# A change to a kernel

A Trainium2 kernel in raw Bass. Each change is traced through the code before it is run; then its result is given, and at the end why.

## The inputs

The reference program's inputs, by name, type and shape:

~~~text
x: float32 [12500, 256]
src: int32 [200000]
dst: int32 [200000]
L0_gnn_W: float32 [256, 512]
L0_gnn_b: float32 [256]
L0_ffn_router_w: float32 [8, 256]
L0_ffn_w1: float32 [8, 256, 256]
L0_ffn_b1: float32 [8, 256]
L0_ffn_w2: float32 [8, 256, 256]
L0_ffn_b2: float32 [8, 256]
~~~

## The kernel

This version passes the check below. Parts that the changes do not touch are left out, as marked.

~~~python
import concourse.bass as bass
from concourse import mybir
from concourse.alu_op_type import AluOpType as ALU
from contextlib import ExitStack
P = 128
N = 12500
D = 256
E = 8
EDGES = 200000
T = (N + P - 1) // P
TAIL = N - (T - 1) * P
NP = T * P
CH = 125
NCH = EDGES // CH
# ... lines 15 to 21 stand in the diff
KEY = 16384
B = 7
NB = T // B
XT = 256
RB = 14
R = 1 << RB
assert R >= NP + XT
NT = (2 * NP + E * (XT - 1)) // XT + 1
DUMMY = NT - 2 * NP // XT
ROWS = E * R + DUMMY * XT
SCALE = 64.0
EPS = 1e-5
class Count:
    def __init__(self, eng, sem):
        self.eng, self.sem, self.base, self.n = eng, sem, 0, 0
    def start(self, base):
        self.base, self.n = base, 0
    def done(self, instruction):
        instruction.then_inc(self.sem, 1)
        self.n += 1
# ... lines 42 to 53 stand in the diff
    ctx = ExitStack()
    with ctx:
        def sb(name, shape, dt):
            return ctx.enter_context(nc.sbuf_tensor(name, shape, dt))
        def sem(name):
            return ctx.enter_context(nc.semaphore(name))
        xs = sb("xs", [P, T, D], f32)
# ... lines 61 to 68 left out
        mv = sb("mv", [P, T, 2], f32)
        rstd = sb("rstd", [P, T], f32)
        nmr = sb("nmr", [P, T], f32)
# ... lines 72 to 78 stand in the diff
        cid = sb("cid", [P, T], i32)
        nid = sb("nid", [P, T], f32)
        gat = sb("gat", [P, T], i32)
        slots = sb("slots", [P, 2, T], i32)
# ... lines 83 to 89 stand in the diff
                self.at = 0
            def take(self, shape, dt):
                n = SIZE[dt]
                for s in shape[1:]:
                    n *= s
                a = arena[0:shape[0], self.at:self.at + n].bitcast(dt)
                self.at += (n + 31) // 32 * 32
                assert self.at <= arena_bytes, self.at
                names = "abcd"[:len(shape) - 1]
                if len(names) > 1:
                    a = a.rearrange(f"p ({' '.join(names)}) -> p {' '.join(names)}",
                                    **{k: s for k, s in zip(names, shape[1:])})
                return a
        one = Arena()
# ... lines 104 to 115 stand in the diff
        xl = one.take([P, 2, D], f16)
        pb = one.take([P, 2, D], f32)
        sf = one.take([P, 2, D], f32)
        wst = one.take([P, 2, D], f32)
        onesh = one.take([P, P], f16)
# ... lines 121 to 135 stand in the diff
        wmi = two.take([P, B], i32)
        wabs = two.take([P, B], f32)
        cst = two.take([P, 2, B], i32)
        three = Arena()
        pg = three.take([P, 2, B, D], f32)
# ... lines 141 to 168 stand in the diff
        h32 = four.take([P, 2, 2, XT], f32)
# ... lines 170 to 191 stand in the diff
        s_wst = sem("s_wst")
        w_prep = sem("w_prep")
        zeroed, iota_ready, consts_ready = sem("zeroed"), sem("iota_ready"), sem("consts_ready")
        pool_done, vec_done = sem("pool_done"), sem("vec_done")
        passed, turn = sem("passed"), sem("turn")
        std_ready, ln_ready, var_ready = sem("std_ready"), sem("ln_ready"), sem("var_ready")
        onehots_ready, onehots_used, last_ready, last_taken = (sem("onehots_ready"), sem("onehots_used"),
                                                               sem("last_ready"), sem("last_taken"))
        xn_ready, xt_ready, xh_ready, xl_ready = sem("xn_ready"), sem("xt_ready"), sem("xh_ready"), sem("xl_ready")
        g_ready, self_added, agg_copied, self_copied = (sem("g_ready"), sem("self_added"), sem("agg_copied"),
                                                        sem("self_copied"))
# ... lines 203 to 209 stand in the diff
        pidx_ready = sem("pidx_ready")
        pg_full = [sem("pg_full0"), sem("pg_full1")]
        pg_used = sem("pg_used")
        t_ready, tt_ready, ttc_ready, lg_ready = sem("t_ready"), sem("tt_ready"), sem("ttc_ready"), sem("lg_ready")
        tparts_ready = sem("tparts_ready")
        ldiff_ready, lexp_ready, msk_ready, pos_ready, sidx_ready = (sem("ldiff_ready"), sem("lexp_ready"),
# ... lines 216 to 223 stand in the diff
                             "y_ready", "y_taken"))
        y_stored = [sem("y_stored0"), sem("y_stored1")]
        experts_done, yidx_ready = sem("experts_done"), sem("yidx_ready")
# ... lines 227 to 233 left out
        def _(sp):
            sp.dma_start(srcs, src_cols).then_inc(s_src, 16)
            sp.dma_start(bgs[:, :], bg.rearrange("(a d) -> a d", a=1).broadcast_to([P, D])).then_inc(s_small, 16)
            sp.dma_start(wgf, wg).then_inc(s_wg, 16)
            for c in range(len(s_x)):
                n = x_chunk if c < len(s_x) - 1 else x_chunk - 1
                sp.dma_start(xs[:, c * x_chunk:c * x_chunk + n, :], tokens(x, c * x_chunk, n)).then_inc(s_x[c], 16)
            sp.wait_ge(zeroed, 1)
            sp.dma_start(xs[0:TAIL, T - 1, :], x[(T - 1) * P:N, :]).then_inc(s_x[-1], 16)
            sp.dma_start(rws[:, :, :].rearrange("p a e -> p (a e)"), rw).then_inc(s_small, 16)
# ... lines 244 to 249 stand in the diff
                sp.dma_start(brow[n:n + 1, :], bpart[:, n, :]).then_inc(s_brows, 16)
            def load_weight(w, e, u, k):
                if u >= 1:
                    sp.wait_ge(w_prep, u)
                sp.dma_start(wst, w[e, :, :].rearrange("(c k) f -> k c f", k=P)).then_inc(s_wst, 16)
            def store_agg(i):
                for k in range(2):
                    sp.wait_ge(agg_copied, 2 * i + k + 1)
                    sp.dma_start(agg_rows[ds((2 * i + k) * P, P), :], pb[:, k, :]).then_inc(agg_stored[k], 16)
            for u in range(2 * E):
                load_weight(w1 if u < E else w2, u % E, u, u % 2)
# ... lines 261 to 271 stand in the diff
                             tok_rows[ds(row, XT), :].rearrange("(h p) d -> p h d", p=P)).then_inc(xd_full[k], 16)
            def store_tile(j, k):
                sp.wait_ge(y_taken, j + 1)
# ... lines 275 to 278 left out
            for j in range(2):
                sp.wait_ge(xt4_ready, j + 1)
                load_tile(j + 2, j)
            with sp.Fori(0, NT // 2 - 2) as i:
                for k in range(2):
                    sp.wait_ge(xt4_ready, 2 * i + k + 3)
# ... lines 285 to 288 left out
            for k in range(2):
                sp.wait_ge(y_stored[k], 16 * (NT // 2))
            sp.sem_inc(experts_done, 1)
            with sp.Fori(0, NB - 1) as b:
                sp.wait_ge(out_ready, b + 1)
                sp.dma_start(tokens(out, b * B, B), xs[:, ds(b * B, B), :]).then_inc(s_out, 16)
            sp.wait_ge(out_ready, NB)
            sp.dma_start(tokens(out, (NB - 1) * B, B - 1), xs[:, (NB - 1) * B:T - 1, :]).then_inc(s_out, 16)
            sp.dma_start(out[(T - 1) * P:N, :], xs[0:TAIL, T - 1, :]).then_inc(s_out, 16)
            sp.wait_ge(s_out, 16 * (NB + 1))
        @block.gpsimd
        def _(pool):
            did = Count(pool, pool_done)
            gp = nc.gpsimd
            gp.iota(iota, [[1, P], [0, 2]], 0, 0, allow_small_or_imprecise_dtypes=True).then_inc(iota_ready, 1)
# ... lines 304 to 319 stand in the diff
            def prepare_weight(ws, e, u, k):
                pool.wait_ge(s_wst, 16 * (u + 1))
                did.done(gp.tensor_scalar(wst, wst, SCALE, None, ALU.mult))
                did.settle()
# ... lines 324 to 342 stand in the diff
                for s in range(B):
                    gp.indirect_dma_start(er[:, k, s, :], None, edge_rows,
                                          bass.IndirectOffsetOnAxis(cst[:, k, s:s + 1], 0)).then_inc(er_full[k], 16)
            with pool.Fori(0, NB // 2) as i:
# ... lines 347 to 366 stand in the diff
            def gather_agg(b, k):
                pool.wait_ge(pidx_ready, b + 1)
                pool.sem_inc(turn, 1)
                for s in range(B):
                    gp.indirect_dma_start(pg[:, k, s, :], None, agg_rows,
                                          bass.IndirectOffsetOnAxis(pidx[:, k, s:s + 1], 0)).then_inc(pg_full[k], 16)
            def scatter_tokens(b, k):
                pool.wait_ge(sidx_ready, b + 1)
                pool.sem_inc(turn, 1)
                for s in range(B):
                    for r in range(2):
                        gp.indirect_dma_start(tok_rows, bass.IndirectOffsetOnAxis(sidx[:, k, r, s:s + 1], 0),
                                              thl[:, k, s, :], None).then_inc(scattered[k], 16)
# ... lines 380 to 383 left out
                gather_agg(2 * i + 2, 0)
                scatter_tokens(2 * i + 1, 1)
# ... lines 386 to 402 stand in the diff
                pool.sem_inc(turn, 1)
                for s in range(B):
# ... lines 405 to 412 left out
        def _(act):
            sc = nc.scalar
            act.wait_ge(var_ready, 1)
            act.wait_ge(iota_ready, 2 + GC)
            sc.activation(rstd[:, :], mv[:, :, 1], ACT.Sqrt, bias=eps[:, :]).then_inc(std_ready, 1)
            act.wait_ge(ln_ready, 1)
            act.wait_ge(s_brows, 48)
            def node_pair(i, first):
                for k in range(2):
                    t = 2 * i + k
                    sc.activation(xn[:, k, :], xs[:, ds(t, 1), :].rearrange("p a d -> p (a d)"), ACT.Identity,
                                  bias=nmr[:, ds(t, 1)], scale=rstd[:, ds(t, 1)]).then_inc(xn_ready, 1)
# ... lines 425 to 430 stand in the diff
                        act.wait_ge(agg_stored[k], 16 * i)
                    sc.activation(pb[:, k, :], bank[5 + k][:, 0:D], ACT.Copy,
                                  scale=1.0 / SCALE).then_inc(agg_copied, 1)
                    if not first:
# ... lines 435 to 443 stand in the diff
                              bias=eps[:, :]).then_inc(std_ready, 1)
                act.wait_ge(ln_ready, b + 2)
                for s in range(B):
                    t = b * B + s
                    sc.activation(t32[:, s, :], xs[:, ds(t, 1), :].rearrange("p a d -> p (a d)"), ACT.Identity,
                                  bias=nmr[:, ds(t, 1)], scale=rstd[:, ds(t, 1)]).then_inc(t_ready, 1)
                for s in range(B):
                    act.wait_ge(tt_ready, b * B + s + 1)
                    sc.activation(tT[:, s % 2, :], bank[s % 2][:, 0:D], ACT.Copy).then_inc(ttc_ready, 1)
                act.wait_ge(ldiff_ready, b + 1)
                sc.activation(lex, lg, ACT.Exp).then_inc(lexp_ready, 1)
# ... lines 455 to 457 left out
            act.wait_ge(tab_ready, 1)
# ... lines 459 to 485 left out
        def _(pe):
            mm = nc.tensor.matmul
            pe.wait_ge(consts_ready, 7)
            def group_of_chunks(g, k, first):
                pe.wait_ge(onehots_ready, g + 1)
                if not first:
                    pe.wait_ge(last_taken, g)
                for c in range(GC):
                    last = mm(bank[4][:, 0:TP], oh_lo[:, k, c // 2, :, c % 2], oh_hi[:, c // 2, :, c % 2],
                              start=(c == 0), stop=(c == GC - 1))
                last.then_inc(onehots_used, 1)
            def node_linear(i, k, first):
                pe.wait_ge(xh_ready, 2 * i + k + 1)
                pe.wait_ge(xl_ready, 2 * i + k + 1)
# ... lines 500 to 509 left out
                mm(bank[5 + k][:, 0:D], onesh, brow, start=False, stop=True).then_inc(g_ready, 1)
            def node_pair(i, first):
# ... lines 512 to 537 stand in the diff
                        pe.wait_ge(t_ready, b * B + s + 1)
                        if not (first and s < 2):
# ... lines 540 to 564 left out
            pe.wait_ge(tab_ready, 1)
            pe.wait_ge(w_prep, 2 * E)
            def tile_in(i, k, j, first):
# ... lines 568 to 571 left out
                for w in range(2):
                    flip = bank[k + 6 * w][:, :].bitcast(f16)
                    for c in range(2):
                        for h in range(2):
                            at = c * XT + h * P
                            last = nc.tensor.transpose(flip[:, at:at + P],
                                                       xd[:, k, h, w * D + c * P:w * D + (c + 1) * P], identh[:, :])
# ... lines 579 to 586 stand in the diff
                    pe.wait_ge(gelu_ready, j - 1)
                for f in range(2):
                    n = 0
                    for c in range(2):
                        for w, a in ((0, 0), (0, 1), (1, 0)):
                            last = mm(bank[2 + k][:, f * XT:(f + 1) * XT],
                                      w1s[:, w, ds(e, 1), c, f * P:(f + 1) * P].rearrange("p a f -> p (a f)"),
# ... lines 594 to 629 stand in the diff
            did = Count(dve, vec_done)
            def step(instruction):
                did.done(instruction)
                did.settle()
# ... lines 634 to 647 left out
            dve.sem_inc(bparts_ready, 1)
            dve.wait_ge(s_wg, 16)
            did.done(ve.tensor_scalar(wgf, wgf, SCALE, None, ALU.mult))
            did.settle()
            did.done(ve.tensor_copy(wgs[:, 0, :, :].rearrange("p a b -> p (a b)"), wgf))
# ... lines 653 to 659 stand in the diff
                did.settle()
                dve.sem_inc(passed, 1)
                for s in range(B):
# ... lines 663 to 681 stand in the diff
                return table[:, ds(g * GC, GC)].rearrange("p (c q) -> p c q", q=2).unsqueeze(2)
            def low_onehots(g, k, first):
# ... lines 684 to 687 left out
            def high_onehots(g, first):
                if not first:
                    dve.wait_ge(onehots_ready, g)
                did.done(ve.tensor_tensor(oh_1, iota[0:CH, 0:H1, :].unsqueeze(1).broadcast_to([CH, GC // 2, H1, 2]),
                                          pairs(hi1, g).broadcast_to([CH, GC // 2, H1, 2]), ALU.is_equal))
                did.done(ve.tensor_tensor(oh_2, iota[0:CH, 0:H2, :].unsqueeze(1).broadcast_to([CH, GC // 2, H2, 2]),
                                          pairs(hi2, g).broadcast_to([CH, GC // 2, H2, 2]), ALU.is_equal))
                did.settle()
                did.done(ve.tensor_tensor(oh_1, oh_1, weigh, ALU.mult))
                did.settle()
                if not first:
                    dve.wait_ge(onehots_used, g)
                for a in range(H1):
                    last = ve.tensor_tensor(oh_hi[:, :, a * H2:(a + 1) * H2, :], oh_2,
                                            oh_1[:, :, a:a + 1, :].broadcast_to([CH, GC // 2, H2, 2]), ALU.mult)
# ... lines 703 to 745 stand in the diff
            def give_chunks(b, k):
                ve.tensor_copy(cst[:, k, :], cid[:, ds(b * B, B)]).then_inc(cid_ready, 1)
            def edge_batch(b, k, i, ahead):
# ... lines 749 to 757 left out
                step(ve.tensor_reduce(wm, eeq, AX.X, ALU.max))
                did.done(ve.tensor_copy(wmi, wm))
                did.done(ve.tensor_scalar(wabs, wm, 0.0, float(NP), ALU.is_equal, ALU.mult))
# ... lines 761 to 767 stand in the diff
            with dve.Fori(0, NB // 2 - 1) as i:
                for k in range(2):
                    did.start(before2 + (2 * i + k) * (PER2 - 1))
                    edge_batch(2 * i + k, k, i, True)
            for k in range(2):
                did.start(before2 + (NB - 2 + k) * (PER2 - 1))
                edge_batch(NB - 2 + k, k, NB // 2 - 1, False)
# ... lines 775 to 781 stand in the diff
                dve.sem_inc(pidx_ready, 1)
            def token_batch(b, k, i, first, ahead):
# ... lines 784 to 792 left out
                dve.sem_inc(passed, 1)
                layer_statistics(b)
                did.settle()
                dve.sem_inc(var_ready, 1)
                dve.wait_ge(std_ready, b + 2)
# ... lines 798 to 847 left out
                dve.sem_inc(sidx_ready, 1)
# ... lines 849 to 859 left out
                    token_batch(2 * i + k, k, i, False, True)
            did.start(start3 + (NB - 2) * PER3)
# ... lines 862 to 870 stand in the diff
            step(ve.tensor_copy(ntf, nt8))
# ... lines 872 to 888 stand in the diff
            step(ve.tensor_scalar(tab[:, 0, :], tej, float(E - 1), None, ALU.min))
            dve.sem_inc(tab_ready, 1)
            step(ve.tensor_tensor(start, cnt[:, :], base8[:, :], ALU.subtract))
            step(ve.tensor_scalar(start, start, float(XT), None, ALU.mult))
            row = slots[:, :, :].rearrange("p r t -> p (r t)")
            step(ve.tensor_scalar(which, row, RB, None, ALU.logical_shift_right))
# ... lines 895 to 901 stand in the diff
            end4 = did.base + did.n
            def take_tokens(j, k, first):
# ... lines 904 to 906 left out
                ve.tensor_copy(xT[:, k, 1, :, :].rearrange("p a b -> p (a b)"),
                               bank[6 + k][:, :].bitcast(f16)[:, 0:2 * XT]).then_inc(xt4_lo, 1)
            def split_hidden(j, k, first):
# ... lines 910 to 912 left out
                ve.tensor_copy(hh[:, k, :, :], h32[:, k, :, :]).then_inc(hh_ready, 1)
                dve.wait_ge(hh_ready, j + 1)
                ve.tensor_tensor(hl[:, k, :, :], h32[:, k, :, :], hh[:, k, :, :], ALU.subtract).then_inc(hl_ready, 1)
            def take_results(i, j, k, first):
# ... lines 917 to 921 left out
                ve.scalar_tensor_tensor(yb[:, k, :, :], bank[4 + k][:, :].rearrange("p (h d) -> p h d", h=2),
                                        1.0 / SCALE, bias, ALU.mult, ALU.add).then_inc(y_taken, 1)
# ... lines 924 to 934 left out
            with dve.Fori(1, NT // 2 - 1) as i:
                step_of_two(i, False)
# ... lines 937 to 943 stand in the diff
                did.settle()
                dve.sem_inc(yidx_ready, 1)
            def result_batch(b, k, i, ahead, base):
# ... lines 947 to 955 left out
                dve.sem_inc(out_ready, 1)
# ... lines 957 to 991 left out
~~~

## The check

Each version is built for the chip and then run in the instruction-level simulator with its race detector on. The run must end, and the outputs must be finite and agree with the reference within bounds. A version can fail by a data race, a semaphore race, a deadlock, NaN or inf, wrong values, a read of memory that it has not written, or a refusal by the build. The simulator fills memory that was never written with NaN and refuses most reads of bytes that still belong to an earlier tile.

## Change 1, to the kernel above

~~~diff
--- before.py
+++ after.py
@@ -15,7 +15,9 @@
 GC = 32
 NG = NCH // GC
 BITS = 7
-EXP0 = 15
+EXP0 = 16
+POW0 = 4 * 6
+GA = 6
 H1, H2 = 4, 25
 TP = H1 * H2
 assert TP >= T
@@ -42,12 +44,12 @@
     def settle(self):
         self.eng.wait_ge(self.sem, self.base + self.n)
 def gnn_moe(nc, x, src_cols, edge_rows, wg, bg, rw, w1, b1, w2, b2, out):
-    f32, f16, bf16, i32, u8 = (mybir.dt.float32, mybir.dt.float16, mybir.dt.bfloat16, mybir.dt.int32,
+    f32, f16, bf16, i32, u16, u8 = (mybir.dt.float32, mybir.dt.float16, mybir.dt.bfloat16, mybir.dt.int32, mybir.dt.uint16,
                                mybir.dt.uint8)
     ACT = mybir.ActivationFunctionType
     AX = mybir.AxisListType
     ds = bass.ds
-    SIZE = {f32: 4, i32: 4, f16: 2, bf16: 2}
+    SIZE = {f32: 4, i32: 4, f16: 2, bf16: 2, u16: 2}
     agg_rows = nc.dram_tensor("agg_rows", [NP + P, D], f32).ap()
     tok_rows = nc.dram_tensor("tok_rows", [ROWS, 2 * D], f16).ap()
     y_rows = nc.dram_tensor("y_rows", [NT * XT, D], f32).ap()
@@ -72,7 +74,6 @@
         mvb = sb("mvb", [P, B, 2], f32)
         bst3 = sb("bst3", [P, B, 6], f32)
         base8 = sb("base8", [P, E], f32)
-        rank4 = sb("rank4", [P, E], f32)[:, :]
         one8 = sb("one8", [P, 1], f32)
         zcol = sb("zcol", [P, 1], f32)
         eps = sb("eps", [P, 1], f32)
@@ -83,7 +84,26 @@
         comb = sb("comb", [P, 2, T], f32)
         cnt = sb("cnt", [P, E], f32)
         tab = sb("tab", [P, 2, NT], i32)
-        arena_bytes = 66944
+        x32 = sb("x32", [P, 2, D], f32)
+        pow2 = sb("pow2", [P, NG], i32)
+        kcode = sb("kcode", [P, CH], f32)[:, :]
+        tri = sb("tri", [P, P], bf16)[:, :]
+        ones = sb("ones", [P, P], bf16)[:, :]
+        rank = sb("rank", [P, E], f32)[:, :]
+        eoff = sb("eoff", [P, E], f32)[:, :]
+        zero8 = sb("zero8", [P, E], f32)[:, :]
+        msk = sb("msk", [P, B + 1, E], bf16)[:, :, :]
+        zt = sb("zt", [P, 2, 2 * D], f16)
+        zrow = sb("zrow", [P, E], i32)
+        nt8 = sb("nt8", [P, E], i32)[:, :]
+        ntf = sb("ntf", [P, E], f32)[:, :]
+        cend = sb("cend", [P, E], f32)[:, :]
+        jidx = sb("jidx", [P, NT], f32)[:, :]
+        tej = sb("tej", [P, NT], f32)[:, :]
+        tst = sb("tst", [P, NT], f32)[:, :]
+        start = sb("start", [P, E], f32)[:, :]
+        yidx = sb("yidx", [P, 2, 2, B], i32)
+        arena_bytes = 60000
         arena = sb("arena", [P, arena_bytes], u8)
         class Arena:
             def __init__(self):
@@ -104,12 +124,17 @@
         lo7 = one.take([CH, NCH], bf16)
         hi1 = one.take([CH, NCH], bf16)
         hi2 = one.take([CH, NCH], bf16)
+        prep = Arena()
+        prep.at = one.at
+        srcs = prep.take([CH, NCH], i32)
+        part = prep.take([CH, NCH], i32)
+        wgf = prep.take([P, 4 * D], f32)
         oh_lo = one.take([CH, 2, GC // 2, P, 2], bf16)
         oh_hi = one.take([CH, GC // 2, TP, 2], bf16)
         oh_1 = one.take([CH, GC // 2, H1, 2], bf16)
         oh_2 = one.take([CH, GC // 2, H2, 2], bf16)
         weigh = one.take([CH, GC // 2, H1, 2], bf16)
-        vbuf = one.take([P, NG, T], i32)
+        vbuf = one.take([P, NG, T], u16)
         iota = one.take([P, P, 2], bf16)
         xn = one.take([P, 2, D], f32)
         xh = one.take([P, 2, D], f16)
@@ -121,15 +146,9 @@
         brow = one.take([P, D], f16)
         bpart = xn[0:1, :, :].rearrange("p a d -> p (a d)").bitcast(f16)[:, 0:3 * D].rearrange("p (n d) -> p n d", d=D)
         brest = pb[0:1, 0, :]
-        srcs = vbuf[0:CH, 0:17, :].rearrange("p a b -> p (a b)")[:, 0:NCH]
-        part = vbuf[0:CH, 17:34, :].rearrange("p a b -> p (a b)")[:, 0:NCH]
-        wgf = vbuf[:, 34:45, :].rearrange("p a b -> p (a b)")[:, 0:4 * D].bitcast(f32)
-        fbuf = Arena().take([P, NG, T], f32)
         two = Arena()
-        g256 = one.take([P, NG], f32)
         er = two.take([P, 2, B, 2 * CH], i32)
         two.at = max(two.at, 33000)
-        kcode = two.take([P, CH], f32)
         ekey = two.take([P, B, CH], f32)
         eeq = two.take([P, B, CH], f32)
         wm = two.take([P, B], f32)
@@ -141,28 +160,16 @@
         thl = three.take([P, 2, B, 2 * D], f16)
         t32 = three.take([P, B, D], f32)
         tT = three.take([P, 2, D], f32)
-        tri = three.take([P, P], bf16)
-        ones = three.take([P, P], bf16)
-        rank = three.take([P, E], f32)
-        eoff = three.take([P, E], f32)
         lg = three.take([P, B, E], f32)
         lex = three.take([P, B, E], f32)
         pr = three.take([P, B, E], f32)
         tmp = three.take([P, B, E], f32)
         oh1 = three.take([P, B, E], f32)
         oh2 = three.take([P, B, E], f32)
-        msk = three.take([P, B + 1, E], bf16)
         pos = three.take([P, B, E], f32)
         r7 = three.take([P, 8, B], f32)
         sidx = three.take([P, 2, 2, B], i32)
         pidx = three.take([P, 2, B], i32)
-        zt = three.take([P, 2 * D], f16)
-        zidx = three.take([P, E, 2], i32)
-        zof = three.take([P, E, 2], f32)
-        nt8 = three.take([P, E], i32)
-        ntf = three.take([P, E], f32)
-        cend = three.take([P, E], f32)
-        zero8 = three.take([P, E], f32)
         four = Arena()
         xd = four.take([P, 2, 2, 2 * D], f16)
         xT = four.take([P, 2, 2, 2, XT], f16)
@@ -170,22 +177,15 @@
         hh = four.take([P, 2, 2, XT], f16)
         hl = four.take([P, 2, 2, XT], f16)
         yb = four.take([P, 2, 2, D], f32)
-        jidx = four.take([P, NT], f32)
+        print("SIZES", three.at, four.at)
+        four.at = (max(three.at, four.at) + 31) // 32 * 32
         tge = four.take([P, NT, E], f32)
-        tgn = four.take([P, NT, E], f32)
-        tej = four.take([P, NT], f32)
-        tst = four.take([P, NT], f32)
-        assert four.at < 30000 and three.at <= 50000
-        four.at = 50000
-        b2s = four.take([P, E, D], f32)
-        four.at = 30000
-        start = four.take([P, E], f32)
         which = four.take([P, 2 * T], i32)
         whichf = four.take([P, 2 * T], f32)
         chosen = four.take([P, 2 * T, E], f32)
+        b2s = four.take([P, E, D], f32)
         five = Arena()
         yg = five.take([P, 2, 2, B, D], f32)
-        yidx = five.take([P, 2, 2, B], i32)
         bank = [ctx.enter_context(nc.psum_tensor(f"bank{i}", [P, 512], f32)) for i in range(8)]
         s_src, s_small, s_wg = sem("s_src"), sem("s_small"), sem("s_wg")
         s_x = [sem(f"s_x{i}") for i in range(NB // 2)]
@@ -203,7 +203,7 @@
         brow_zeroed, bparts_ready, s_brows, s_b2 = sem("brow_zeroed"), sem("bparts_ready"), sem("s_brows"), sem("s_b2")
         agg_stored = [sem("agg_stored0"), sem("agg_stored1")]
         s_brow = sem("s_brow")
-        cid_ready = sem("cid_ready")
+        cid_ready, scaled, x32_ready = sem("cid_ready"), sem("scaled"), sem("x32_ready")
         er_full = [sem("er_full0"), sem("er_full1")]
         gat_ready = sem("gat_ready")
         consts3_ready = sem("consts3_ready")
@@ -216,8 +216,8 @@
                                                                      sem("msk_ready"), sem("pos_ready"),
                                                                      sem("sidx_ready"))
         scattered = [sem("scattered0"), sem("scattered1")]
-        zidx_ready, zeros_stored, dummies_stored = sem("zidx_ready"), sem("zeros_stored"), sem("dummies_stored")
-        all_stored, tab_ready, jidx_ready, zt_ready = sem("all_stored"), sem("tab_ready"), sem("jidx_ready"), sem("zt_ready")
+        zrow_ready, zeros_stored, dummies_stored = sem("zrow_ready"), sem("zeros_stored"), sem("dummies_stored")
+        tab_ready, zt_ready = sem("tab_ready"), sem("zt_ready")
         xd_full = [sem("xd_full0"), sem("xd_full1")]
         xt4_ready, xt4_hi, xt4_lo, h_ready, gelu_ready, hh_ready, hl_ready, y_ready, y_taken = (
             sem(n) for n in ("xt4_ready", "xt4_hi", "xt4_lo", "h_ready", "gelu_ready", "hh_ready", "hl_ready",
@@ -244,6 +244,10 @@
             sp.dma_start(b1s[:, :, :].rearrange("p a e -> p (a e)"), b1).then_inc(s_small, 16)
             sp.wait_ge(s_small, 48)
             sp.dma_start(agg_rows[NP:NP + P, :], bgs[:, :]).then_inc(s_brow, 16)
+            sp.wait_ge(zt_ready, 1)
+            for j in range(DUMMY):
+                sp.dma_start(tok_rows[E * R + j * XT:E * R + (j + 1) * XT, :].rearrange("(h p) d -> p h d", p=P),
+                             zt[:, :, :]).then_inc(dummies_stored, 16)
             sp.wait_ge(brow_zeroed, 1)
             sp.wait_ge(bparts_ready, 1)
             for n in range(3):
@@ -261,11 +265,19 @@
                 store_agg(u)
             with sp.Fori(2 * E, T // 2) as i:
                 store_agg(i)
-            sp.wait_ge(tab_ready, 1)
-            sp.wait_ge(all_stored, 1)
+            sp.wait_ge(zrow_ready, 1)
             sp.dma_start(b2s.rearrange("p a e -> p (a e)"),
                          b2.rearrange("e d -> (e d)").rearrange("(a n) -> a n", a=1).broadcast_to([P, E * D])
                          ).then_inc(s_b2, 16)
+            sp.wait_ge(dummies_stored, 16 * DUMMY)
+            for k in range(2):
+                sp.wait_ge(scattered[k], 16 * 2 * B * (NB // 2))
+            for e in range(E):
+                row = sp.value_load(zrow[0:1, e:e + 1], min_val=0, max_val=E * R - XT)
+                sp.dma_start(tok_rows[ds(row, XT), :].rearrange("(h p) d -> p h d", p=P),
+                             zt[:, :, :]).then_inc(zeros_stored, 16)
+            sp.wait_ge(zeros_stored, 16 * E)
+            sp.wait_ge(tab_ready, 1)
             def load_tile(j, k):
                 row = sp.value_load(tab[0:1, 1, ds(j, 1)], min_val=0, max_val=ROWS - XT)
                 sp.dma_start(xd[:, k, :, :],
@@ -304,16 +316,18 @@
             gp.memset(brow, 0.0).then_inc(brow_zeroed, 1)
             for j in range(GC):
                 gp.memset(weigh[:, j // 2, :, j % 2], 2.0 ** (BITS * j + EXP0 - 127)).then_inc(iota_ready, 1)
+            gp.memset(zt[:, :, :], 0.0).then_inc(zt_ready, 1)
             gp.memset(onesh, 1.0).then_inc(consts_ready, 1)
+            did.done(gp.iota(pow2[:, :].bitcast(f32), [[1, NG]], POW0 // 4, 0, allow_small_or_imprecise_dtypes=True))
             gp.memset(xs[:, T - 1, :], 0.0).then_inc(zeroed, 1)
             gp.memset(one8[:, :], 1.0).then_inc(consts_ready, 1)
             gp.memset(zcol[:, :], 0.0).then_inc(consts_ready, 1)
             gp.memset(eps[:, :], EPS).then_inc(iota_ready, 1)
-            gp.iota(g256, [[256, NG]], 0, 0, allow_small_or_imprecise_dtypes=True).then_inc(consts_ready, 1)
             gp.iota(nid[:, :], [[P, T]], 0, 1, allow_small_or_imprecise_dtypes=True).then_inc(consts_ready, 1)
             did.done(gp.memset(ident[:, :], 0.0))
             did.done(gp.memset(identh[:, :], 0.0))
             did.settle()
+            gp.tensor_scalar(pow2[:, :], pow2[:, :].bitcast(f32), float(4 << 23), None, ALU.mult).then_inc(consts_ready, 1)
             for m in (ident, identh):
                 gp.affine_select(out=m[:, :], in_=m[:, :], compare_op=ALU.not_equal, fill=1.0, base=0,
                                  pattern=[[-1, P]], channel_multiplier=1).then_inc(consts_ready, 1)
@@ -324,19 +338,36 @@
                 did.done(gp.tensor_copy(ws[:, 0, e, :, :], wst))
                 did.settle()
                 gp.tensor_tensor(ws[:, 1, e, :, :], wst, ws[:, 0, e, :, :], ALU.subtract).then_inc(w_prep, 1)
+            def low_tokens(i, first):
+                for k in range(2):
+                    pool.wait_ge(x32_ready, 2 * i + k + 1)
+                    if not first:
+                        pool.wait_ge(g_ready, 2 * i + k - 1)
+                    gp.tensor_tensor(xl[:, k, :], x32[:, k, :], xh[:, k, :], ALU.subtract).then_inc(xl_ready, 1)
             def add_self(i):
                 for k in range(2):
                     pool.wait_ge(self_copied, 2 * i + k + 1)
                     xt_ = xs[:, ds(2 * i + k, 1), :].rearrange("p a d -> p (a d)")
                     gp.tensor_tensor(xt_, xt_, sf[:, k, :], ALU.add).then_inc(self_added, 1)
+            gp.iota(kcode, [[KEY, CH]], KEY, 0, allow_small_or_imprecise_dtypes=True).then_inc(consts3_ready, 1)
+            did.done(gp.memset(tri, 1.0))
+            gp.memset(ones, 1.0).then_inc(consts3_ready, 1)
+            gp.memset(msk, 0.0).then_inc(consts3_ready, 1)
+            gp.memset(zero8, 0.0).then_inc(consts3_ready, 1)
+            gp.iota(rank, [[-1, E]], E, 0, allow_small_or_imprecise_dtypes=True).then_inc(consts3_ready, 1)
+            gp.iota(eoff, [[R, E]], 0, 0, allow_small_or_imprecise_dtypes=True).then_inc(consts3_ready, 1)
+            did.settle()
+            gp.affine_select(out=tri, in_=tri, compare_op=ALU.is_gt, fill=0.0, base=0,
+                             pattern=[[1, P]], channel_multiplier=-1).then_inc(consts3_ready, 1)
             pool.wait_ge(s_small, 48)
             for u in range(2 * E):
+                low_tokens(u, u == 0)
                 prepare_weight(w1s if u < E else w2s, u % E, u, u % 2)
                 add_self(u)
             with pool.Fori(2 * E, T // 2) as i:
+                low_tokens(i, False)
                 add_self(i)
             pool.wait_ge(cid_ready, 1)
-            gp.iota(kcode, [[KEY, CH]], KEY, 0, allow_small_or_imprecise_dtypes=True).then_inc(consts_ready, 1)
             def gather_edges(b, k):
                 pool.wait_ge(cid_ready, b + 2)
                 pool.sem_inc(turn, 1)
@@ -347,20 +378,6 @@
                 for k in range(2):
                     gather_edges(2 * i + k, k)
             pool.wait_ge(gat_ready, 1)
-            did.done(gp.memset(tri, 1.0))
-            did.done(gp.memset(ones, 1.0))
-            did.done(gp.memset(msk, 0.0))
-            did.done(gp.memset(zero8, 0.0))
-            did.done(gp.iota(rank, [[-1, E]], E, 0, allow_small_or_imprecise_dtypes=True))
-            did.done(gp.iota(eoff, [[1, E]], 0, 0, allow_small_or_imprecise_dtypes=True))
-            did.done(gp.iota(zof, [[0, E], [P, 2]], 0, 1, allow_small_or_imprecise_dtypes=True))
-            did.done(gp.memset(zt, 0.0))
-            did.settle()
-            gp.tensor_scalar(eoff, eoff, float(R), None, ALU.mult).then_inc(consts3_ready, 1)
-            gp.affine_select(out=tri, in_=tri, compare_op=ALU.is_gt, fill=0.0, base=0,
-                             pattern=[[1, P]], channel_multiplier=-1).then_inc(consts3_ready, 1)
-            for j in range(2 * DUMMY):
-                pool.dma_start(tok_rows[E * R + j * P:E * R + (j + 1) * P, :], zt).then_inc(dummies_stored, 16)
             for k in range(2):
                 pool.wait_ge(agg_stored[k], 16 * (T // 2))
             pool.wait_ge(s_brow, 16)
@@ -386,17 +403,6 @@
             gather_agg(NB - 1, 1)
             scatter_tokens(NB - 2, 0)
             scatter_tokens(NB - 1, 1)
-            pool.wait_ge(zidx_ready, 1)
-            for e in range(E):
-                for h in range(2):
-                    gp.indirect_dma_start(tok_rows, bass.IndirectOffsetOnAxis(zidx[:, e, h:h + 1], 0),
-                                          zt, None).then_inc(zeros_stored, 16)
-            for k in range(2):
-                pool.wait_ge(scattered[k], 16 * 2 * B * (NB // 2))
-            pool.wait_ge(zeros_stored, 16 * 2 * E)
-            pool.wait_ge(dummies_stored, 16 * 2 * DUMMY)
-            pool.sem_inc(all_stored, 1)
-            pool.wait_ge(tab_ready, 1)
             pool.wait_ge(experts_done, 1)
             def gather_results(b, k):
                 pool.wait_ge(yidx_ready, b + 1)
@@ -425,6 +431,9 @@
                 for k in range(2):
                     act.wait_ge(xt_ready, 2 * i + k + 1)
                     sc.activation(xh[:, k, :], bank[k][:, 0:D], ACT.Copy).then_inc(xh_ready, 1)
+                    if not first:
+                        act.wait_ge(xl_ready, 2 * i + k - 1)
+                    sc.activation(x32[:, k, :], bank[k][:, 0:D], ACT.Copy).then_inc(x32_ready, 1)
                 for k in range(2):
                     act.wait_ge(g_ready, 2 * i + k + 1)
                     if not first:
@@ -435,9 +444,16 @@
                         act.wait_ge(self_added, 2 * i + k - 1)
                     sc.activation(sf[:, k, :], bank[2 + k][:, 0:D], ACT.Copy,
                                   scale=1.0 / SCALE).then_inc(self_copied, 1)
+            def scale_group(g):
+                act.wait_ge(last_taken, g + 1)
+                v = vbuf[:, ds(g, 1), :].rearrange("p a t -> p (a t)")
+                sc.activation(v.bitcast(bf16), v, ACT.Copy, scale=pow2[:, ds(g, 1)].bitcast(f32)).then_inc(scaled, 1)
             node_pair(0, True)
             with act.Fori(1, T // 2) as i:
                 node_pair(i, False)
+                scale_group(i - 1)
+            for g in range(T // 2 - 1, NG):
+                scale_group(g)
             def token_batch(b, k):
                 act.wait_ge(var_ready, b + 2)
                 sc.activation(rstd[:, ds(b * B, B)], mv[:, ds(b * B, B), 1], ACT.Sqrt,
@@ -512,26 +528,27 @@
                 for k in range(2):
                     pe.wait_ge(xn_ready, 2 * i + k + 1)
                     if not first:
-                        pe.wait_ge(xl_ready, 2 * i + k - 1)
+                        pe.wait_ge(x32_ready, 2 * i + k - 1)
                     for c in range(2):
                         last = nc.tensor.transpose(bank[k][:, c * P:(c + 1) * P], xn[:, k, c * P:(c + 1) * P],
                                                    ident[:, :])
                     last.then_inc(xt_ready, 1)
                 node_linear(i, 0, first)
                 node_linear(i, 1, first)
+            for g in range(GA):
+                group_of_chunks(g, g % 2, g == 0)
             pe.wait_ge(s_brows, 48)
             node_pair(0, True)
-            group_of_chunks(0, 0, True)
+            group_of_chunks(GA, 0, False)
             node_pair(1, False)
-            group_of_chunks(1, 1, False)
-            with pe.Fori(1, T // 4) as i:
+            group_of_chunks(GA + 1, 1, False)
+            with pe.Fori(1, (NG - GA) // 2) as i:
                 for u in range(2):
                     node_pair(2 * i + u, False)
-                    group_of_chunks(2 * i + u, u, False)
-            node_pair(T // 2 - 1, False)
-            for g in range(T // 4 * 2, NG):
-                group_of_chunks(g, g % 2, False)
-            pe.wait_ge(consts3_ready, 2)
+                    group_of_chunks(2 * i + GA + u, u, False)
+            with pe.Fori(NG - GA, T // 2) as i:
+                node_pair(i, False)
+            pe.wait_ge(consts3_ready, 7)
             def token_batch(b, k, first):
                 for s in range(B + 1):
                     if s < B:
@@ -579,8 +596,7 @@
                 last.then_inc(xt4_ready, 1)
             def expert_of(j):
                 return pe.value_load(tab[0:1, 0, ds(j, 1)], min_val=0, max_val=E - 1)
-            def tile_hidden(j, k, first):
-                e = expert_of(j)
+            def tile_hidden(j, k, e, first):
                 pe.wait_ge(xt4_hi, j + 1)
                 pe.wait_ge(xt4_lo, j + 1)
                 if not first:
@@ -594,36 +610,37 @@
                                       xT[:, k, a, c, :], start=(n == 0), stop=(n == 5))
                             n += 1
                 last.then_inc(h_ready, 1)
-            def tile_out(j, k, first):
-                e = expert_of(j)
+            def tile_out(j, k, e, first):
                 pe.wait_ge(hh_ready, j + 1)
                 pe.wait_ge(hl_ready, j + 1)
                 if not first:
                     pe.wait_ge(y_taken, j - 1)
-                for h in range(2):
-                    n = 0
-                    for c in range(2):
-                        for a, w in ((hh, 0), (hh, 1), (hl, 0)):
+                n = 0
+                for c in range(2):
+                    for a, w in ((hh, 0), (hl, 0), (hh, 1)):
+                        for h in range(2):
                             last = mm(bank[4 + k][:, h * D:(h + 1) * D], a[:, k, c, h * P:(h + 1) * P],
                                       w2s[:, w, ds(e, 1), c, :].rearrange("p a d -> p (a d)"),
                                       start=(n == 0), stop=(n == 5))
-                            n += 1
+                        n += 1
                 last.then_inc(y_ready, 1)
             def step_of_two(i, first):
+                e = [expert_of(2 * i), expert_of(2 * i + 1), expert_of(2 * i + 2)]
                 for k in range(2):
                     j = 2 * i + k
                     tile_in(i + 1, k, j + 2, False)
-                    tile_hidden(j + 1, 1 - k, first and k == 0)
-                    tile_out(j, k, first)
+                    tile_hidden(j + 1, 1 - k, e[k + 1], first and k == 0)
+                    tile_out(j, k, e[k], first)
             tile_in(0, 0, 0, True)
             tile_in(0, 1, 1, True)
-            tile_hidden(0, 0, True)
+            tile_hidden(0, 0, expert_of(0), True)
             step_of_two(0, True)
             with pe.Fori(1, NT // 2 - 1) as i:
                 step_of_two(i, False)
-            tile_hidden(NT - 1, 1, False)
-            tile_out(NT - 2, 0, False)
-            tile_out(NT - 1, 1, False)
+            e = [expert_of(NT - 2), expert_of(NT - 1)]
+            tile_hidden(NT - 1, 1, e[1], False)
+            tile_out(NT - 2, 0, e[0], False)
+            tile_out(NT - 1, 1, e[1], False)
         @block.vector
         def _(dve):
             ve = nc.vector
@@ -653,7 +670,7 @@
             did.settle()
             did.done(ve.tensor_tensor(wgs[:, 1, :, :].rearrange("p a b -> p (a b)"), wgf,
                                       wgs[:, 0, :, :].rearrange("p a b -> p (a b)"), ALU.subtract))
-            first_stats = did.n
+            before = did.n
             def layer_statistics(b):
                 for s in range(B):
                     did.done(ve.bn_stats(bst3[:, s, :], xs[:, ds(b * B + s, 1), :].rearrange("p a d -> p (a d)")))
@@ -663,19 +680,6 @@
                     did.done(ve.bn_aggr(mvb[:, s, :], bst3[:, s, :]))
                 did.settle()
                 did.done(ve.tensor_copy(mv[:, ds(b * B, B), :], mvb[:, :, :]))
-            per = 2 * B + 1
-            for c in range(len(s_x)):
-                dve.wait_ge(s_x[c], 16 if c < len(s_x) - 1 else 32)
-                for k in range(2):
-                    did.start(first_stats + (2 * c + k) * per)
-                    layer_statistics(2 * c + k)
-            did.settle()
-            dve.sem_inc(var_ready, 1)
-            dve.wait_ge(std_ready, 1)
-            did.done(ve.reciprocal(rstd[:, :], rstd[:, :]))
-            did.settle()
-            ve.scalar_tensor_tensor(nmr[:, :], mv[:, :, 0], -1.0, rstd[:, :], ALU.mult, ALU.mult).then_inc(ln_ready, 1)
-            before = did.base + did.n
             dve.wait_ge(iota_ready, 2 + GC)
             dve.wait_ge(consts_ready, 7)
             def pairs(table, g):
@@ -703,43 +707,48 @@
                 last.then_inc(onehots_ready, 1)
             def take_group(g):
                 dve.wait_ge(onehots_used, g + 1)
-                ve.tensor_scalar(vbuf[:, ds(g, 1), :].rearrange("p a t -> p (a t)"), bank[4][:, 0:T].bitcast(i32), 23,
-                                 None, ALU.logical_shift_right).then_inc(last_taken, 1)
-            def low_tokens(i):
-                for k in range(2):
-                    dve.wait_ge(xh_ready, 2 * i + k + 1)
-                    ve.tensor_tensor(xl[:, k, :], bank[k][:, 0:D], xh[:, k, :], ALU.subtract).then_inc(xl_ready, 1)
-            def group(g, k, tiles):
-                did.start(before + 3 * g)
+                sums = bank[4][:, 0:T].bitcast(u16).rearrange("p (t h) -> p t h", h=2)
+                ve.tensor_scalar(vbuf[:, ds(g, 1), :].rearrange("p a t -> p (a t)"), sums[:, :, 1], 7, None,
+                                  ALU.logical_shift_right).then_inc(last_taken, 1)
+            def group(g, k, first, base):
+                did.start(base)
                 low_onehots(g, k, isinstance(g, int) and g < 2)
-                if not (isinstance(g, int) and g == 0):
+                if not first:
                     take_group(g - 1)
-                if tiles:
-                    if not (isinstance(g, int) and g == 0):
-                        dve.wait_ge(g_ready, 2 * g)
-                    low_tokens(g)
-                high_onehots(g, isinstance(g, int) and g == 0)
-            group(0, 0, True)
-            group(1, 1, True)
-            with dve.Fori(1, T // 4) as i:
-                for k in range(2):
-                    group(2 * i + k, k, True)
-            for g in range(T // 4 * 2, NG):
-                group(g, g % 2, g < T // 2)
+                high_onehots(g, first)
+            per = 2 * B + 1
+            for c in range(len(s_x)):
+                if c < GA:
+                    group(c, c % 2, c == 0, before)
+                    before += 3
+                dve.wait_ge(s_x[c], 16 if c < len(s_x) - 1 else 32)
+                for k in range(2):
+                    did.start(before)
+                    layer_statistics(2 * c + k)
+                    before += per
+            did.settle()
+            dve.sem_inc(var_ready, 1)
+            dve.wait_ge(std_ready, 1)
+            did.done(ve.reciprocal(rstd[:, :], rstd[:, :]))
+            did.settle()
+            ve.scalar_tensor_tensor(nmr[:, :], mv[:, :, 0], -1.0, rstd[:, :], ALU.mult, ALU.mult).then_inc(ln_ready, 1)
+            before += 1
+            with dve.Fori(GA // 2, NG // 2) as i:
+                for k in range(2):
+                    group(2 * i + k, k, False, before + 3 * (2 * i + k - GA))
+            did.start(before + 3 * (NG - GA))
             take_group(NG - 1)
-            dve.wait_ge(last_taken, NG)
-            step(ve.scalar_tensor_tensor(fbuf, vbuf, 0.0, g256[:, :].unsqueeze(2).broadcast_to([P, NG, T]), ALU.is_gt,
-                                         ALU.mult))
-            step(ve.tensor_tensor(fbuf, fbuf, vbuf, ALU.add))
-            step(ve.tensor_reduce(rstd[:, :], fbuf.rearrange("p g t -> p t g"), AX.X, ALU.max))
-            group, field = gat, slots[:, 0, :]
-            step(ve.tensor_copy(cid[:, :], rstd[:, :]))
-            step(ve.tensor_scalar(group[:, :], cid[:, :], 8, None, ALU.logical_shift_right))
-            step(ve.tensor_scalar(field, cid[:, :], 255, None, ALU.bitwise_and))
-            step(ve.tensor_scalar(nmr[:, :], field, float(EXP0), 0.0, ALU.subtract, ALU.max))
+            dve.wait_ge(scaled, NG)
+            step(ve.tensor_reduce(rstd[:, :], vbuf.bitcast(bf16).rearrange("p g t -> p t g"), AX.X, ALU.max))
+            group_of, field = gat, slots[:, 0, :]
+            bits = rstd[:, :].bitcast(i32)
+            step(ve.tensor_scalar(group_of[:, :], bits, 25, None, ALU.logical_shift_right))
+            step(ve.tensor_scalar(group_of[:, :], group_of[:, :], float((POW0 + 4) // 4), 0.0, ALU.subtract, ALU.max))
+            step(ve.tensor_scalar(bits, bits, 0x01FF0000, 128 << 23, ALU.bitwise_and, ALU.bitwise_or))
+            step(ve.tensor_scalar(nmr[:, :], rstd[:, :], 8.0, float(EXP0), ALU.mult, ALU.subtract))
             step(ve.tensor_scalar(field, nmr[:, :], 293.0, None, ALU.mult))
             step(ve.tensor_scalar(field, field, 11, None, ALU.logical_shift_right))
-            step(ve.scalar_tensor_tensor(cid[:, :], group[:, :], float(GC), field, ALU.mult, ALU.add))
+            step(ve.scalar_tensor_tensor(cid[:, :], group_of[:, :], float(GC), field, ALU.mult, ALU.add))
             dve.sem_inc(cid_ready, 1)
             before2 = did.base + did.n
             PER2 = 9
@@ -761,7 +770,7 @@
                 did.settle()
                 step(ve.tensor_scalar(wmi, wmi, KEY - 1, None, ALU.bitwise_and))
                 step(ve.tensor_tensor(gat[:, ds(b * B, B)], wmi, wabs, ALU.add))
-            dve.wait_ge(consts_ready, 8)
+            dve.wait_ge(consts3_ready, 7)
             did.start(before2)
             give_chunks(0, 0)
             give_chunks(1, 1)
@@ -775,7 +784,7 @@
             assert did.n == PER2 - 1
             before3 = did.base + did.n
             dve.sem_inc(gat_ready, 1)
-            dve.wait_ge(consts3_ready, 2)
+            dve.wait_ge(consts3_ready, 7)
             def give_rows(b, k):
                 did.done(ve.tensor_copy(pidx[:, k, :], gat[:, ds(b * B, B)]))
                 did.settle()
@@ -862,9 +871,8 @@
             token_batch(NB - 2, 0, NB // 2 - 1, False, True)
             did.start(start3 + (NB - 1) * PER3 - 1)
             token_batch(NB - 1, 1, NB // 2 - 1, False, False)
-            step(ve.tensor_tensor(zof, zof, base8[:, :].unsqueeze(2).broadcast_to([P, E, 2]), ALU.add))
-            step(ve.tensor_copy(zidx, zof))
-            dve.sem_inc(zidx_ready, 1)
+            step(ve.tensor_copy(zrow[:, :], base8[:, :]))
+            dve.sem_inc(zrow_ready, 1)
             step(ve.tensor_tensor(cnt[:, :], base8[:, :], eoff, ALU.subtract))
             step(ve.tensor_scalar(nt8, cnt[:, :], float(XT - 1), None, ALU.add))
             step(ve.tensor_scalar(nt8, nt8, 8, None, ALU.logical_shift_right))
@@ -872,17 +880,13 @@
             step(ve.tensor_tensor_scan(cend, ntf, zero8, 0.0, ALU.add, ALU.add))
             step(ve.tensor_copy(cnt[:, :], cend))
             step(ve.tensor_copy(base8[:, :], ntf))
-            step(ve.tensor_copy(rank4, rank))
-            dve.sem_inc(jidx_ready, 1)
-            dve.wait_ge(all_stored, 1)
-            dve.wait_ge(jidx_ready, 1)
             step(ve.tensor_tensor_scan(jidx, one8[:, :].broadcast_to([P, NT]), zcol[:, :].broadcast_to([P, NT]), -1.0, ALU.add,
                                        ALU.add))
             step(ve.tensor_tensor(tge, cnt[:, :].unsqueeze(1).broadcast_to([P, NT, E]),
                                   jidx.unsqueeze(2).broadcast_to([P, NT, E]), ALU.is_le))
             step(ve.tensor_reduce(tej, tge, AX.X, ALU.add))
-            step(ve.tensor_tensor(tgn, tge, base8[:, :].unsqueeze(1).broadcast_to([P, NT, E]), ALU.mult))
-            step(ve.tensor_reduce(tst, tgn, AX.X, ALU.add))
+            step(ve.tensor_tensor(tge, tge, base8[:, :].unsqueeze(1).broadcast_to([P, NT, E]), ALU.mult))
+            step(ve.tensor_reduce(tst, tge, AX.X, ALU.add))
             step(ve.tensor_tensor(tst, jidx, tst, ALU.subtract))
             step(ve.tensor_scalar(tst, tst, float(XT), None, ALU.mult))
             step(ve.scalar_tensor_tensor(tab[:, 1, :], tej, float(R), tst, ALU.mult, ALU.add))
@@ -895,7 +899,7 @@
             step(ve.tensor_scalar(whichf, which, -1.0, float(E), ALU.mult, ALU.add))
             step(ve.tensor_scalar(row, row, R - 1, None, ALU.bitwise_and))
             step(ve.tensor_tensor(chosen, whichf.unsqueeze(2).broadcast_to([P, 2 * T, E]),
-                                  rank4.unsqueeze(1).broadcast_to([P, 2 * T, E]), ALU.is_equal))
+                                  rank.unsqueeze(1).broadcast_to([P, 2 * T, E]), ALU.is_equal))
             step(ve.tensor_tensor(chosen, chosen, start.unsqueeze(1).broadcast_to([P, 2 * T, E]), ALU.mult))
             step(ve.tensor_reduce(whichf, chosen, AX.X, ALU.add))
             step(ve.tensor_tensor(row, row, whichf, ALU.add))
@@ -937,7 +941,6 @@
             split_hidden(NT - 1, 1, False)
             take_results(NT // 2 - 1, NT - 2, 0, False)
             take_results(NT // 2 - 1, NT - 1, 1, False)
-            dve.wait_ge(experts_done, 1)
             def give_slots(b, k, base):
                 did.start(base)
                 did.done(ve.tensor_copy(yidx[:, k, :, :], slots[:, :, ds(b * B, B)]))
~~~

### Trace

1. Hunks in order.
 - Constants: EXP0=16, POW0=24, GA=6; u16 added.
 - Own SBUF tensors for x32, pow2, kcode, tri, ones, rank, eoff, zero8, msk, zt, zrow, nt8, ntf, cend, jidx, tej, tst, start, yidx; arena 66944 to 60000; rank4 gone.
 - Arena: `prep` aliases srcs/part/wgf over the one-hot buffers; vbuf becomes u16; fbuf and g256 go; `three`, `four`, `five` shrink.
 - Semaphores: scaled, x32_ready, zrow_ready added; zidx_ready, all_stored, jidx_ready removed.
 - SP: stores the dummy rows and zero rows itself, and waits on scattered.
 - Pool: pow2, zt, constants up front, low_tokens; zero scatters removed.
 - ACT: x32 copy, scale_group.
 - PE: GA groups run ahead; expert registers passed in; tile_out loop reordered over bank 4+k.
 - DVE: groups interleaved with statistics, new decode, zrow, waits dropped.

2. Does the arena hold? `one`: lo7, hi1, hi2 9600; oh_lo to 25984; oh_hi 32384; oh_1 32640; oh_2 34240; weigh 34496; vbuf (9800 padded to 9824) 44320; iota 44832; xn 46880; xh 47904; xl 48928; pb 50976; sf 53024; wst 55072; onesh 55328; brow 55840. `three` ends at 39872. `four` restarts there: tge 43264, which 44064, whichf 44864, chosen 51136, b2s 59328. The assert at 60000 holds with 672 bytes spare.

3. Can the prep aliases be overwritten early? srcs 9600..16000, part 16000..22400, wgf 22400..26496. group(0) writes oh_lo k=0 (9600..17792) on the DVE, the engine that read srcs and part before its wgf work, which contains `did.settle()`. oh_hi's first bytes overlap wgf's end, but high_onehots settles at `before + 2` or more first, which covers the subtract reading wgf. group(1) is later still. No overlap is left open.

4. Counts. consts_ready: onesh, one8, zcol, nid, pow2, two affine_selects = 7, as waited for. iota_ready: iota, 32 memsets, eps = 34 = 2+GC. consts3_ready: kcode, ones, msk, zero8, rank, eoff, tri = 7. pow2's iota is settled before its in-place tensor_scalar. All match.

5. Does the new decode work? The PSUM high half shifted by 7 is the exponent field, 16+7j+(0..6), at most 239, so it fits bf16's 8 significant bits. The u16 read of PSUM is element aligned, which the Trainium skill's PSUM page allows. pow2[g] has exponent field 4(6+g), at most 220. The product's exponent field lies in 4(7+g)..4(7+g)+3, so max picks the latest group. `bits >> 25` gives 7+g, minus 7 is g. Mask 0x01FF0000 or 128<<23 gives field/8; times 8 minus 16 restores 7j+k. At 223: 223*293>>11 = 31. A zero gives 2.0, so 0. Decode is right.

6. scale_group order: ACT waits `last_taken, g + 1`, rewrites vbuf in place, and the DVE reduces after `scaled, NG`. Trips: the loop i=1..48 scales 0..47, then 48 and 49. Its pow2 read follows from DVE's own `consts_ready, 7` wait before take_group. The rstd overwrite follows the last ACT node_pair, which precedes the last scale_group on a FIFO engine.

7. Could PE, DVE and Pool deadlock? PE runs groups 0..5 first; group g needs onehots_ready g+1 and last_taken g, and DVE group(g) takes g-1 after onehots_used g. At c=5 DVE takes group 4, so PE group 5 proceeds. Then the last two statistics chunks, var_ready, ln_ready. PE's loop i=1..21 gives node pairs 2..43 and groups 8..49; pairs 44..48 follow. DVE's Fori covers 6..49, with did bases advancing 3 per group and 15 per statistics call. ACT after pair i needs last_taken i, which is six groups behind PE. Pool's low_tokens(u) precedes prepare_weight(u), so SP's store_agg(u-1) is fed by earlier work. No cycle appears.

8. x32 handshake: Pool reads xh and x32 after x32_ready 2i+k+1; ACT wrote xh before x32 on its FIFO. xl reuse waits g_ready 2i+k-1; x32 reuse waits xl_ready 2i+k-1. ACT's next xh write follows xt_ready of pair i, issued on PE after node_linear(i-1,k), which waited for xl_ready. bank[k] reuse waits x32_ready 2i+k-1. Ordered.

9. SP's stores: zt_ready comes from Pool's memset. Eight dummy DMAs reach 128 = 16*DUMMY, with NT=106 and DUMMY=8. zrow copies base8, settled by `step`, then zrow_ready. Eight zero stores start at e*R+count and are waited for in full. SP also waits on scattered before load_tile overwrites pg/thl bytes. b2s covers old sf, wst, onesh, brow, whose use ended before the agg gathers DVE consumed; the token-batch waits inside are partly left out. tge and chosen lie above `three`, so the dropped all_stored wait costs nothing. yidx is its own tensor, and Pool's yg gathers still wait for experts_done.

10. Expert registers: i at most 51 reads entries 102, 103, 104; hidden(j+1) uses e[k+1] and out(j) uses e[k]. The tail uses 104 and 105. Correct.

11. tile_out's reorder. Old order: h outer, six matmuls per half, start at n=0. New lines: `for a, w in ((hh, 0), (hl, 0), (hh, 1)):` then `for h in range(2):` with `start=(n == 0)` and n advanced after both halves. The output is `bank[4 + k][:, h * D:(h + 1) * D]`, columns 0:256 and 256:512 of one [P, 512] fp32 tensor, exactly one 2 KiB bank, on all four quadrants. Are two groups open together?
 - n=0,h=0, start: clears the bank's bits, writes columns 0:256 with hh·w2hi (c=0), sets their bits.
 - n=0,h=1, start: clears the bits of the whole bank, including columns 0:256, data kept; writes 256:512.
 - n=1,h=0, no start: bits of 0:256 are clear, so hl·w2hi overwrites hh·w2hi.
 - n=1,h=1: bits set, adds properly.
 - n=2..5: both halves add.

 So half h=0 loses its c=0 hh·w2hi term, the main product over 128 of the 256 hidden channels. The Trainium skill's PSUM page describes precisely this: the second `first_mm` clears the first group's bits, with no error raised.

12. Does anything restore it? take_results reads bank[4+k] once after y_ready, and both halves feed yb and the output. w2 is split into high and low f16, so what is dropped is the dominant part, not a correction. It happens for every tile, k=0 and 1, on every schedule. tile_hidden keeps f outermost, so each of its groups is finished before the next start and it is unaffected.

13. Weighing: no race, hang, space fault or illegal operand was found on the printed lines; some waits are unseen. By the PSUM page the accumulation fault is certain on a chip and gives finite numbers there, as the lost term is overwritten by written data. The forecast is a run that ends with wrong expert outputs for the first 128 rows of each 256-row tile, caught by the comparison with the reference.

Verdict before the run: it gives wrong values (chance of passing: 4 in 100).

### Result

The version failed with a data race.

~~~text
RaceCondition: Single-core race (core 0)
READ(xs) without proper synchronization with prior op WRITE(xs) which is Pool instruction #304, but this READ is only synchronized with Pool instructions through #302.
Prior Instruction I-844 :  PL TensorTensor out=[dt.float32@xs_set:R[Pool_tmp_849][[25088, 128], [1, 256]]] in=[dt.float32@xs_set:R[Pool_tmp_849][[25088, 128], [1, 256]], dt.float32@arena_set+13000:[[15000, 128], [1, 256]]] op=AluOpType.add  update:S[self_added]++1
Current Instruction I-5007 : DVE TensorTensor wait:S[pg_full1]>=784 out=[dt.float32@xs_set+23296:[[25088, 128], [1, 1792]]] in=[dt.float32@xs_set+23296:[[25088, 128], [1, 1792]], dt.float32@arena_set+1792:[[15000, 128], [1, 1792]]] op=AluOpType.add  update:S[vec_done]++1
~~~

## Trying a fix

The current instruction is the last token batch's DVE add of `pg` to `xs`: offset 23296 is 91 × 256, tiles 91 to 97. The prior one, Pool #304, is `add_self`'s add at `k = 1`; `sf` element 13000 is byte 52000, 1024 past `sf`'s start. The last pass runs two `low_tokens` subtractions, #301 and #302, then #303 and #304. PE waits for the former; ACT leaves the last two adds unwaited. `pg_full1` reports gathers, not the Pool adds issued before them. The change moved all Pool increments of `consts3_ready` ahead of `add_self`, so DVE's wait lost that order. DVE needs `self_added` at T = 98, once, before any token batch; this also orders `sf` before `b2s`. Separately, step 11's accumulation fault needs one start per bank.

~~~diff
--- before.py
+++ after.py
@@ -622,5 +622,5 @@
                             last = mm(bank[4 + k][:, h * D:(h + 1) * D], a[:, k, c, h * P:(h + 1) * P],
                                       w2s[:, w, ds(e, 1), c, :].rearrange("p a d -> p (a d)"),
-                                      start=(n == 0), stop=(n == 5))
+                                      start=(n == 0 and h == 0), stop=(n == 5))
                         n += 1
                 last.then_inc(y_ready, 1)
@@ -786,4 +786,5 @@
             dve.sem_inc(gat_ready, 1)
             dve.wait_ge(consts3_ready, 7)
+            dve.wait_ge(self_added, T)
             def give_rows(b, k):
                 did.done(ve.tensor_copy(pidx[:, k, :], gat[:, ds(b * B, B)]))
~~~

49 pairs give exactly 98 increments of `self_added`, all issued before the edge gathers that DVE has already consumed, so the wait is exact and cannot deadlock. In `tile_out`, the first start clears the whole bank; the first matmul of `h = 1` then overwrites on clear bits, and later ones add in both halves. The risks are a simulator that clears less than the bank, or a race in the expert phase behind left-out waits. A pass is more likely than not. Chance of passing: 77 in 100.

The patched version stopped with an error in the simulator.

~~~text
RuntimeError: I-2980: start=False matmul into bank4 outside an open accumulation group in that PSUM bank (none started, already stopped, or the data belongs to another group): missing start=True?
~~~

### A second try, on top of the first

The first race is gone; the accumulation repair fell short. The simulator refuses a `start=False` matmul into `bank4` outside an open group. In the patched `tile_out`, only `n == 0 and h == 0` starts. The next matmul, `h = 1`, writes columns 256:512 of the same bank with `start=False` and has no start of its own, so it is the likely I-2980; the other printed writer of `bank[4]`, `group_of_chunks`, starts at `c == 0`. Giving `h = 1` its own start inside the interleaving brings back step 11's loss, because it clears the bits of `h = 0`. A repair must give each half a start and finish one before the other starts. So `h` goes outermost, with `n` reset per half. That undoes only the faulty nesting: the term order, register passing and all other parts of the change stay.

~~~diff
--- before.py
+++ after.py
@@ -616,12 +616,12 @@
                 if not first:
                     pe.wait_ge(y_taken, j - 1)
-                n = 0
-                for c in range(2):
-                    for a, w in ((hh, 0), (hl, 0), (hh, 1)):
-                        for h in range(2):
+                for h in range(2):
+                    n = 0
+                    for c in range(2):
+                        for a, w in ((hh, 0), (hl, 0), (hh, 1)):
                             last = mm(bank[4 + k][:, h * D:(h + 1) * D], a[:, k, c, h * P:(h + 1) * P],
                                       w2s[:, w, ds(e, 1), c, :].rearrange("p a d -> p (a d)"),
-                                      start=(n == 0 and h == 0), stop=(n == 5))
-                        n += 1
+                                      start=(n == 0), stop=(n == 5))
+                            n += 1
                 last.then_inc(y_ready, 1)
             def step_of_two(i, first):
~~~

Each half now runs six matmuls in one group, started at `n == 0` and stopped at `n == 5`, before the other half starts. The second start clears bits but keeps the first half's finished data, as in the passing kernel. `last` is still the twelfth matmul, so `y_ready` keeps its count. No buffer or wait changes. What remains is a fault in later expert or result code that neither run has reached; the handshakes printed there look ordered. Chance of passing: 86 in 100.

The patched version passed the check.

The run confirms both repairs together in the simulator; the patched version was not run on a chip, and neither hunk was run alone. The wait cures the race by ordering all the `add_self` adds before the token batches read `xs` and before `b2s` is loaded over `sf`. The loop edit cures the accumulation fault but gives up the interleaving of the two halves.

Try 2 misreads the refusal in "the next matmul, `h = 1`, writes columns 256:512": the group of `h = 0` was still open in that bank. It stopped at its own `n == 5`, so by the words of the message the twelfth matmul, `h = 1` and `n == 5`, was outside. The message does not say which of the twelve I-2980 is. Nor is "A repair must give each half a start" true: one start, with a stop only at the twelfth, keeps all twelve inside one group.

## Why change 1 failed

The rule that decides the race comes from the message: a wait covers Pool only up to the instruction whose completion it observes. In the passing kernel the DVE waited `consts_ready, 8` and `consts3_ready, 2`, whose last increments came from Pool instructions behind the `add_self` loop.

The second fault has two rules. By the Trainium skill's PSUM page, a start clears the written-bits of the whole bank on the quadrants that it writes, so two groups open there at once cannot both start. By the refusal, in the simulator a matmul without a start, written as these are, must lie in a group still open in its bank; the stop of `h = 0` at `n == 5` closed it. The old nesting, with `h` outermost, kept both rules.

On a chip the gap is long, but the Trainium skill's GPSIMD page says consecutive Pool instructions are no barrier between Q7 cores and completion gates only waiters, so issuing gathers later guarantees nothing; whether harm would occur is unclear.

The trace in hindsight. Step 4's counts are right, but it stopped there: it matched `consts3_ready` = 7 only as a count, and did not ask what the old waits had ordered besides the constants. The diff shows the `kcode` iota and the `tri`, `ones`, `msk` block leaving their places after `add_self(i)`. On the printed lines, listing who then waits for `self_added` gives only ACT, up to 96 of 98. The DVE add that reads `xs` stands on left-out lines of `token_batch`; the message shows the add and its wait on `pg_full1`.

Step 8 followed `xl` and `x32` but not the `xs` adds. Step 9 is false too: it said the use of old `sf` "ended before the agg gathers DVE consumed". `b2s`, at 51136 to 59328, overlaps `sf` at 50976 to 53024, and no printed wait ordered the last adds before that DMA. The new wait precedes `zrow_ready` and so orders it as well.

The fault in steps 11 and 12 is real by the PSUM page, but `tile_out` comes after the token batches, where the race was met first, and no run reached its wrong values. Whether the simulator would have run on to them or refused a matmul first, no run shows. Step 13 was therefore false in finding no race on the printed lines and in forecasting a run that ends.

To carry over. When constants that signal a semaphore move earlier on their engine, list every earlier instruction that the old wait also covered, and check that the last trip of a loop in between, here the final two `self_added` increments, is still waited for by whoever reads its output. When two halves of one PSUM bank are interleaved, check the stop flags as well as the starts.
